# A change to a kernel

A Trainium2 kernel in raw Bass. Each change is traced through the code before it is run; then its result is given, and at the end why.

## The inputs

From the reference program:

~~~python
kernel_name = 'mk_audio_tower_d1_tok_aud1d512_r4_2ed2b3'
~~~

The reference program's inputs, by name, type and shape:

~~~text
x: float32 [64, 5000]
L0_tok_weight: float32 [16, 5000, 128]
L0_tok_bias: float32 [16, 128]
L0_tok_mask: float32 [5000, 128]
L0_attn_W_dq: float32 [128, 64]
L0_attn_W_uq: float32 [64, 128]
L0_attn_W_qr: float32 [64, 16]
L0_attn_W_dkv: float32 [128, 85]
L0_attn_W_ukv: float32 [85, 256]
L0_attn_W_kr: float32 [128, 16]
L0_attn_W_o: float32 [128, 128]
L0_attn_q_ln_g: float32 [64]
L0_attn_q_ln_b: float32 [64]
L0_attn_kv_ln_g: float32 [85]
L0_attn_kv_ln_b: float32 [85]
L0_ffn_gate_w: float32 [64, 128]
L0_ffn_w1: float32 [64, 128, 64]
L0_ffn_w3: float32 [64, 128, 64]
L0_ffn_w2: float32 [64, 64, 128]
L0_ffn_sw1: float32 [128, 128]
L0_ffn_sw3: float32 [128, 128]
L0_ffn_sw2: float32 [128, 128]
~~~

## The kernel

This version passes the check below. Parts that the changes do not touch are left out, as marked.

~~~python
import math
from contextlib import ExitStack
from itertools import islice
import numpy as np
import concourse.bass as bass
from concourse import mybir
ALU = mybir.AluOpType
ACT = mybir.ActivationFunctionType
AX = mybir.AxisListType
F32 = mybir.dt.float32
BF16 = mybir.dt.bfloat16
U32 = mybir.dt.uint32
I32 = mybir.dt.int32
P = 128
B, S, G, D = 64, 16, 5000, 128
NCH = 2 * B * (S // 2) // P
GC = G // P
GREM = G - GC * P
UC = GC // 3
UNITS = 6
RING = 2 * UNITS
NH, DH, R = 8, 16, 2
DK = DH + R
QP, KVP, RD = D // 2, 2 * D // 3, D // 8
E, H = 64, 64
SLOTS, SLOTS2 = 64, 32
NCH1 = 5
DIRECT = NCH - 2
ROWS = (E * SLOTS, E * SLOTS2)
PAIRS = E // 2
PG = 4
GROUPS1, GROUPS = ROWS[0] // (PG * P), sum(ROWS) // (PG * P)
ROUTE_SCALE = 2.5
CAP = 256
GATHERED_EARLY = 4
WREM = 16
LEAD = 3
SCATTERED = {4: (0,), 5: (1,), 6: (2, 3), 7: (4,)}
HELD = 4
POOL_SHARE = (3, 3)
VECTOR_SHARE = (2, 1, 1, 1, 1)
EPS = 1e-5
NEG = -3.0e38
SCALE = 1.0 / math.sqrt(DK)
FAR = 100000.0
C_ID, C_IOTA, C_COS, C_SIN, C_PAR, C_W = 0, 128, 192, 208, 224, 226
C_QKV = 2 * P
M_BEFORE, M_UPTO, M_SAME, M_W = 0, P, 2 * P, 3 * P
def EXPERTS(g):
    slots = SLOTS if g < GROUPS1 else SLOTS2
    count = PG * P // slots
    return (g if g < GROUPS1 else g - GROUPS1) * count, count, slots
def X_BANK(i):
    return (0, 3, 4, 6, 0)[i]
def T_BANK(g):
    return 2 if g < GROUPS1 else (0, 2)[g % 2]
def U_BANK(g):
    return 5 if g == 1 else 1 if g < GROUPS1 else (1, 5)[g % 2]
def M_BANK(g):
    return 4 if g < GROUPS1 else (3, 4)[g % 2]
def Y_BANK(g):
    return 7 if g < GROUPS1 else (7, 6)[g % 2]
def A_BANK(j):
    return {NCH - 2: 0, NCH - 1: 5}.get(j, 6)
def MASK_BANK(t):
    return (5, 7, 2)[t]
def SPLIT(t):
    return HELD + (2, 2, 4)[t]
def QUARTER(t, n):
    edges = (0, HELD, SPLIT(t), 10, UC)
    return edges[n], edges[n + 1]
def MID_TILE(g):
    return g % 2 + (0 if g < GROUPS1 else 2)
def shape_constants():
    c = np.zeros((P, C_W), np.float32)
    c[:, C_ID:C_ID + P] = np.eye(P)
    c[:, C_IOTA:C_IOTA + E] = np.arange(E)
    c[:, C_COS:C_COS + S] = np.cos(np.arange(S))
    c[:, C_SIN:C_SIN + S] = np.sin(np.arange(S))
    c[:, C_PAR:C_PAR + 2] = np.arange(P)[:, None] // SLOTS == np.arange(2)[None]
    return c
def order_masks():
    half, batch = np.arange(P) // B, np.arange(P) % B
    m = np.zeros((P, M_W), np.float32)
    m[:, M_BEFORE:M_BEFORE + P] = batch[:, None] < batch[None, :]
    m[:, M_UPTO:M_UPTO + P] = batch[:, None] <= batch[None, :]
    m[:, M_SAME:M_SAME + P] = batch[:, None] * 2 + half[:, None] < batch[None, :] * 2 + half[None, :]
    return m
def tower_kernel(nc, x, tok_w, tok_b, tok_mask, W_dq, W_uq, W_qr, W_dkv, W_ukv, W_kr, W_o,
                 q_ln_g, q_ln_b, kv_ln_g, kv_ln_b, gate_w, w1, w3, w2, sw1, sw3, sw2, consts, masks, out):
    with ExitStack() as ctx:
        def sb(name, shape, dt=F32):
            return ctx.enter_context(nc.sbuf_tensor(name, shape, dt))
        def sem(name):
            return ctx.enter_context(nc.semaphore(name))
        xs_dram, ys_dram = ([nc.dram_tensor(f"expert_{name}_{r + 1}", (ROWS[r], D), F32, kind="Internal").ap()
                             for r in range(2)] for name in ("inputs", "outputs"))
        bank = [ctx.enter_context(nc.psum_tensor(f"bank{i}", [P, 512], F32)) for i in range(8)]
# ... lines 99 to 105 left out
        ltri = sb("ltri", [P, P], BF16)
        ones = sb("ones", [P, P], BF16)
        wproj = sb("wproj", [P, QP + KVP])
        wuq = sb("wuq", [P, D])
        wukv = sb("wukv", [P, 2 * D])
        lnp = sb("lnp", [P, 4])
        woT = sb("woT", [P, D])
        gwT = sb("gwT", [P, E])
        rope_in = sb("rope_in", [P, 2, RD])
        wkr = sb("wkr", [P, S, R, NH])
        wqr = sb("wqr", [P, S, R, NH])
        half = sb("half", [P, 2])
        shift = sb("shift", [P, 2])
        offset = sb("offset", [P, 2])
        hres = sb("hres", [P, NCH, D])
        xf = sb("xf", [P, NCH, D])
        xfT = sb("xfT", [P, NCH * P])
        xnT = sb("xnT", [P, P])
        oT = sb("oT", [P, P])
        stats = sb("stats", [P, 4, 6])
        warm = sb("warm", [P, 1])
        mv = sb("mv", [P, 4, 2])
        rstd = sb("rstd", [P, 4])
        qkn = sb("qkn", [P, QP + KVP])
        cqT = sb("cqT", [P, P])
        ckvT = sb("ckvT", [P, P])
# ... lines 132 to 139 left out
        topi = sb("topi", [P, NCH, 8], U32)
# ... lines 141 to 145 left out
        rank = sb("rank", [P, 2])
        slot = sb("slot", [P, NCH, 2])
# ... lines 148 to 150 left out
        def ring_view(a, n):
            return ring[:, a:a + n]
# ... lines 153 to 177 left out
        def far(j):
            return bank[A_BANK(j)][:, 2 * P:2 * P + 2]
        def raw(j):
            return bank[A_BANK(j)][:, 0:(2 * j + 2) * NH]
        def o_raw(j):
            return bank[A_BANK(j)][:, P:P + D]
        more = [bank[1][:, 0:2 * D], bank[1][:, 2 * D:4 * D], bank[4][:]]
        query = bank[3][:, C_QKV:C_QKV + D].rearrange("p (h d) -> p h d", d=DH)
        query_rope = bank[3][:, C_QKV + D:C_QKV + D + RD].rearrange("p (r h) -> p h r", r=R)
        ident = cst[:, C_ID:C_ID + P]
        iota = cst[:, C_IOTA:C_IOTA + E]
        s_x, s_cst, s_rem, s_mrem = sem("x_in"), sem("cst_in"), sem("rem_in"), sem("mrem_in")
        s_pw, s_qw, s_tw, s_sw = sem("proj_w_in"), sem("qkv_w_in"), sem("turned_w_in"), sem("shared_w_in")
        s_mask = [sem(f"mask_in{t}") for t in range(3)]
        s_ring = [sem(f"ring_in{i}") for i in range(RING)]
        s_w13, s_w2 = sem("w13_in"), sem("w2_in")
        s_xs = [sem(f"xs_in{i}") for i in range(GROUPS // 2)]
        s_ones, s_onesx, s_ltri, s_zsrc, s_zero = (sem("ones_set"), sem("ones_row_set"), sem("ltri_set"),
                                                   sem("zero_source"), [sem("slots_zeroed_1"), sem("slots_zeroed_2")])
        s_xTp, s_xTs, s_wTp, s_wT, s_rope = (sem("x_transposed"), sem("xT_copied"), sem("w_transposed"),
                                             sem("wT_copied"), sem("rope_turned"))
        s_masked, s_pmask, s_remm, s_tok = sem("piece_masked"), sem("unit_masked_pool"), sem("rem_masked"), sem("third_summed")
        s_held = sem("mask_held")
        s_hres = sem("h_kept")
        s_var_h, s_var_qk, s_var_h2 = sem("variance_h"), sem("variance_qk"), sem("variance_h2")
        s_rstd_h, s_rstd_qk, s_rstd_h2 = sem("rstd_h"), sem("rstd_qk"), sem("rstd_h2")
        s_off = sem("norm_offset")
        s_xn, s_xnT, s_xnTs, s_proj = sem("xn"), sem("xn_transposed"), sem("xnT_copied"), sem("projected")
        s_qkn, s_qkT, s_qkTs, s_qkv, s_kv = (sem("qk_normed"), sem("qk_transposed"), sem("qkT_copied"), sem("qkv"),
                                             sem("qkv_copied"))
        s_prod, s_v = sem("keys_times_query"), sem("values")
        s_sc, s_p, s_o, s_oT, s_oTs, s_att = (sem("scores"), sem("probs"), sem("heads"), sem("o_transposed"),
                                              sem("oT_copied"), sem("attended"))
        s_xf, s_xfT, s_xfTs, s_gate = sem("xf"), sem("xf_transposed"), sem("xfT_copied"), sem("gate_logits")
        s_sel, s_rank, s_slot, s_scat = (sem("selected"), sem("ranked"), sem("slots"),
                                                  [sem("scattered_1"), sem("scattered_2")])
        s_top, s_exp, s_gidx = sem("top2"), sem("top2_exp"), sem("gather_slots")
# ... lines 215 to 228 left out
        s_dve, s_pool = sem("vector_chain"), sem("gpsimd_chain")
        tw = tok_w[:, 0:GC * P, :].rearrange("e (p c) n -> e p (c n)", c=GC)
        tm = tok_mask[0:GC * P, :].rearrange("(p c) n -> p (c n)", c=GC)
        def both(j, t, a, b):
            r = (j % 2) * UNITS + 2 * t
            return ring[:, r * UC * D:(r + 2) * UC * D].rearrange("p (u f) -> p u f", u=2)[:, :, a * D:b * D]
        def unit(j, q, a=0, b=UC):
            r = (j % 2) * UNITS + q
            return ring[:, (r * UC + a) * D:(r * UC + b) * D]
        block = ctx.enter_context(nc.Block())
        @block.sync
        def _(sp):
            for j in range(NCH):
                for q in range(UNITS):
# ... lines 243 to 256 left out
                    if j == 1 and q == UNITS - 1:
                        sp.dma_start(wproj[:, 0:QP], W_dq).then_inc(s_pw, 16)
                        sp.dma_start(wproj[:, QP:QP + KVP], W_dkv).then_inc(s_pw, 16)
                        sp.dma_start(rope_in[:, 0, :], W_kr).then_inc(s_pw, 16)
                        sp.dma_start(rope_in[0:QP, 1, :], W_qr).then_inc(s_pw, 16)
                        sp.dma_start(wuq[0:QP, :], W_uq).then_inc(s_qw, 16)
                        sp.dma_start(wukv[0:KVP, :], W_ukv).then_inc(s_qw, 16)
                        for i, (v, n) in enumerate(((q_ln_g, QP), (q_ln_b, QP), (kv_ln_g, KVP), (kv_ln_b, KVP))):
                            sp.dma_start(lnp[0:n, i:i + 1], v.rearrange("(n a) -> n a", a=1)).then_inc(s_qw, 16)
# ... lines 266 to 272 left out
            def load_w2(par, rows, pairs):
                a, b = rows
                sp.dma_start(w2p[64 * par + a:64 * par + b, pairs[0]:pairs[1]],
                             w2[par + 2 * pairs[0]:2 * pairs[1]:2, a:b].rearrange("i h d -> h i d")).then_inc(s_w2, 16)
# ... lines 277 to 279 left out
            def load_slots(r, i):
                t = 8 * i - (PG * GROUPS1 if r else 0)
                sp.dma_start(xs[:, 8 * i:8 * i + 8, :],
                             xs_dram[r][P * t:P * (t + 8), :].rearrange("(i p) d -> p i d", p=P)).then_inc(s_xs[i], 16)
            def store_group(g):
                r, t = (0, PG * g) if g < GROUPS1 else (1, PG * (g - GROUPS1))
                sp.wait_ge(s_ys, g + 1)
                sp.dma_start(ys_dram[r][P * t:P * (t + PG), :].rearrange("(i p) d -> p i d", p=P),
                             ys[:, PG * g:PG * g + PG, :]).then_inc(s_yout[r], 16)
# ... lines 289 to 304 left out
            def write_out():
                for i in range(NCH // 2):
                    sp.wait_ge(s_fin, 2 * i + 2)
                    for par in range(2):
                        sp.dma_start(out[:, 4 * i + par:4 * i + 4:2, :],
                                     fin[64 * par:64 * par + 64, 2 * i:2 * i + 2, :]).then_inc(s_out, 16)
# ... lines 311 to 321 left out
        def _(pool):
# ... lines 323 to 328 left out
            def root(s_var, n, a, b, s_rstd):
                pool.wait_ge(s_var, n)
                pool.tensor_tensor(rstd[:, a:b], mv[:, a:b, 1], half[:, 0:b - a], ALU.pow).then_inc(s_rstd, 1)
            pieces = iter([(j, q) for j in range(NCH) for q in range(UNITS)])
            def mask_pieces(n):
                for j, q in islice(pieces, n):
                    pool.wait_ge(s_ring[(j % 2) * UNITS + q], 16 * (j // 2 + 1))
                    if j == 0:
                        pool.wait_ge(s_mask[q // 2], 16)
                    m = (q // 2) * UC
                    pool.tensor_tensor(unit(j, q, SPLIT(q // 2), UC), unit(j, q, SPLIT(q // 2), UC), mask[:, (m + SPLIT(q // 2)) * D:(m + UC) * D],
                                       ALU.mult).then_inc(s_pmask, 1)
            def root_h(j):
                root(s_var_h, j + 1, 0, 1, s_rstd_h)
            def root_qk(j):
                root(s_var_qk, j + 1, 1, 3, s_rstd_qk)
            def root_h2(j):
                root(s_var_h2, j + 1, 3, 4, s_rstd_h2)
            def scatter(j):
                if j == 0:
                    pool.wait_ge(s_zero[0], 32)
                if j == NCH1:
                    pool.wait_ge(s_zero[1], 16)
                pool.wait_ge(s_slot, j + 1)
                for k in range(2):
                    pool.indirect_dma_start(
                        out=xs_dram[j // NCH1], out_offset=bass.IndirectOffsetOnAxis(ap=s_idx[:, j, k:k + 1], axis=0),
                        in_=xf[:, j, :], in_offset=None, bounds_check=ROWS[j // NCH1] - 1, oob_is_err=False).then_inc(s_scat[j // NCH1], 16)
            for c in range(NCH):
                b, d = c - 2, c - 3
# ... lines 359 to 368 left out
            def mid(g):
                pool.wait_ge(s_sil, g + 1)
                if g >= 2:
                    pool.wait_ge(s_t2, g - 1)
                pool.tensor_tensor(hm[g % 2].rearrange("p i (a h) -> p i a h", a=2),
                                   sil[g % 2].rearrange("p i (a h) -> p i a h", a=1).to_broadcast([P, PG, 2, H]),
                                   gt[g % 2].rearrange("p i (a h) -> p i a h", a=2), ALU.mult).then_inc(s_hm, 1)
            pool.wait_ge(s_held, 4)
            pool.wait_ge(s_masked, 6)
# ... lines 378 to 397 left out
            def gather(j):
                r = j // NCH1
                for k in range(2):
                    pool.indirect_dma_start(
                        out=yg[:, 2 * j + k, :], out_offset=None, in_=ys_dram[r],
                        in_offset=bass.IndirectOffsetOnAxis(ap=g_idx[:, j, k:k + 1], axis=0),
                        bounds_check=ROWS[r] - 1, oob_is_err=False).then_inc(s_yg[j], 16)
            pool.wait_ge(s_gidx, 2)
            pool.wait_ge(s_yout[0], 16 * GROUPS1)
# ... lines 407 to 415 left out
        def _(act):
            act.dma_start(cst[:], consts).then_inc(s_cst, 16)
            def hold_mask(t):
                act.wait_ge(s_mask[t], 16)
                act.copy(bank[MASK_BANK(t)][:], mask[:, t * UC * D:(t * UC + HELD) * D]).then_inc(s_held, 1)
            hold_mask(0)
            hold_mask(1)
            for i in range(5):
                act.wait_ge(s_xTp, i + 1)
                w = min(8, GC - 8 * i) * B
                act.copy(xT[:, 512 * i:512 * i + w], bank[X_BANK(i)][:, 0:w]).then_inc(s_xTs, 1)
            act.wait_ge(s_onesx, 1)
            act.copy(xrem[0:GREM, :], bank[X_BANK(4)][0:GREM, 448:512]).then_inc(s_xTs, 1)
            hold_mask(2)
            act.wait_ge(s_xTs, 6)
            for t in range(3):
                last = act.copy(more[t], mask[:, (t * UC + HELD) * D:(t * UC + SPLIT(t)) * D])
            last.then_inc(s_held, 1)
            def keep_h(j):
                act.wait_ge(s_tok, 3 * j + 3)
                act.copy(hres[:, j, :], bank[0][:, 0:D]).then_inc(s_hres, 1)
            offsets = [0]
            def norm(out, v, i):
                act.mul(offset[:, i:i + 1], shift[:, i:i + 1], rstd[:, 3 * i:3 * i + 1]).then_inc(s_off, 1)
                offsets[0] += 1
                act.wait_ge(s_off, offsets[0])
                return act.activation(out, v, ACT.Identity, bias=offset[:, i:i + 1], scale=rstd[:, 3 * i:3 * i + 1])
            def norm_h(j):
                act.wait_ge(s_rstd_h, j + 1)
                if j >= 1:
                    act.wait_ge(s_qkT, j)
                norm(xn, hres[:, j, :], 0).then_inc(s_xn, 1)
            def norm_xf(j):
                act.wait_ge(s_rstd_h2, j + 1)
                norm(xf[:, j, :], hres[:, j, :], 1).then_inc(s_xf, 1)
            def copy_xnT(j):
                act.wait_ge(s_xnT, j + 1)
                act.copy(xnT[:], bank[3][:, 0:P]).then_inc(s_xnTs, 1)
            def copy_qkv(j):
                turned_qk(j)
                heads_k(j)
                heads_v(j)
            def turned_qk(j):
                act.wait_ge(s_qkT, j + 1)
                act.activation(cqT[0:QP, :], bank[3][0:QP, 0:P], ACT.Identity, bias=lnp[0:QP, 1:2], scale=lnp[0:QP, 0:1])
                act.activation(ckvT[0:KVP, :], bank[3][0:KVP, P:2 * P], ACT.Identity,
                               bias=lnp[0:KVP, 3:4], scale=lnp[0:KVP, 2:3]).then_inc(s_qkTs, 1)
            def heads_k(j):
                act.wait_ge(s_qkv, j + 1)
                act.copy(kcat[:, 2 * j:2 * j + 2, :, DH:DK].rearrange("p a h r -> p a r h"),
                         bank[3][:, C_QKV + D + RD:C_QKV + D + 3 * RD].rearrange("p (a r h) -> p a r h", a=2, r=R))
                if j >= DIRECT:
                    act.copy(qcat[:, :, 0:DH], query)
                    act.copy(qcat[:, :, DH:DK], query_rope)
                act.copy(kcat[:, 2 * j:2 * j + 2, :, 0:DH],
                         bank[3][:, 0:2 * D].rearrange("p (a h d) -> p a h d", a=2, d=DH)).then_inc(s_kv, 1)
            def heads_v(j):
                act.wait_ge(s_v, j + 1)
                act.copy(vcat[:, :, 2 * j:2 * j + 2].rearrange("p f a -> p a f"),
                         bank[3][:, 0:2 * D].rearrange("p (a f) -> p a f", a=2)).then_inc(s_kv, 1)
            def probs(j):
                n = 2 * j + 2
                act.wait_ge(s_sc, j + 1)
                act.activation(raw(j), sc[:, 0:n * NH], ACT.Exp, scale=SCALE).then_inc(s_p, 1)
            def copy_oT(j):
                act.wait_ge(s_oT, j + 1)
                act.copy(oT[:], bank[A_BANK(j)][:, 0:P]).then_inc(s_oTs, 1)
            def copy_xfT(j):
                act.wait_ge(s_xfT, j + 1)
                act.copy(xfT[:, P * j:P * j + P], bank[A_BANK(j)][:, 256:384]).then_inc(s_xfTs, 1)
            for c in range(NCH):
                a, b, d = c - 1, c - 2, c - 3
                if c == 2:
                    act.wait_ge(s_qw, 16 * 6)
                if c == 2:
                    act.wait_ge(s_wTp, 1)
                    act.copy(woT[:], bank[6][:, 0:D]).then_inc(s_wT, 1)
                    act.copy(gwT[:], bank[6][:, D:D + E]).then_inc(s_wT, 1)
                if a >= 0:
                    keep_h(a)
                if c == 3:
                    act.wait_ge(s_zsrc, 1)
                    for i in range(2):
                        act.dma_start(xs_dram[0].rearrange("(p r) d -> p (r d)", p=P)[:, 2048 * i:2048 * (i + 1)],
                                      zeros).then_inc(s_zero[0], 16)
                if c == 5:
                    act.dma_start(xs_dram[1].rearrange("(p r) d -> p (r d)", p=P), zeros).then_inc(s_zero[1], 16)
                if d >= 0:
                    copy_oT(d)
                if b >= 0:
                    copy_xnT(b)
                if d >= 0:
                    norm_xf(d)
                    copy_xfT(d)
                if b >= 0:
                    copy_qkv(b)
                if c == NCH - 1:
                    norm_h(a)
                    copy_xnT(a)
                if b >= 0:
                    probs(b)
                if 0 <= a < NCH - 2:
                    norm_h(a)
            def copy_xsT(g):
                act.wait_ge(s_t1, g + 1)
                if g >= 2:
                    act.wait_ge(s_m1, g - 1)
                act.copy(xsT[g % 2], bank[T_BANK(g)][:]).then_inc(s_xsT, 1)
            def silu(g):
                act.wait_ge(s_m1, g + 1)
                if g >= 2:
                    act.wait_ge(s_hm, g - 1)
                both = bank[U_BANK(g)][:].rearrange("p (i f) -> p i f", f=2 * H)
                if g < GROUPS1:
                    for par in range(2):
                        act.activation(gt[g % 2][:, :, H * par:H * par + H], both[:, :, H:2 * H], ACT.Identity,
                                       scale=cst[:, C_PAR + par:C_PAR + par + 1])
                act.activation(sil[g % 2], both[:, :, 0:H], ACT.Silu).then_inc(s_sil, 1)
            def copy_midT(g):
                act.wait_ge(s_t2, g + 1)
                if g >= 2:
                    act.wait_ge(s_m2, g - 1)
                act.copy(hT[g % 2], bank[M_BANK(g)][:]).then_inc(s_hT, 1)
            def copy_y(g):
                act.wait_ge(s_m2, g + 1)
                act.copy(ys[:, PG * g:PG * g + PG, :], bank[Y_BANK(g)][:].rearrange("p (i d) -> p i d", d=D)).then_inc(s_ys, 1)
            def silu_shared(i):
                act.wait_ge(s_sh1, i + 1)
                if i == 1:
                    act.wait_ge(s_shs, 1)
                act.activation(ssil, bank[1][:], ACT.Silu).then_inc(s_ssil, 1)
            def score_exp(first, last):
                act.wait_ge(s_top, last)
                act.activation(ew[:, 0, first:last], top[:, first:last, 0:2], ACT.Exp, scale=-1.0).then_inc(s_exp, 1)
            j, k, l = NCH - 3, NCH - 2, NCH - 1
            keep_h(l)
            score_exp(0, NCH1)
            turned_qk(k)
            norm_h(l)
            heads_k(k)
            copy_oT(j)
            heads_v(k)
            copy_xsT(0)
            copy_xnT(l)
            copy_xsT(1)
            probs(k)
            silu(0)
            turned_qk(l)
            norm_xf(j)
            silu(1)
            copy_xsT(2)
            copy_xfT(j)
            heads_k(l)
            heads_v(l)
            copy_midT(0)
            copy_xsT(3)
            silu(2)
            copy_oT(k)
            copy_midT(1)
            copy_y(0)
# ... lines 576 to 621 left out
            with act.If(full == 1):
                with act.Fori(0, PAIRS) as i:
                    for j in range(NCH):
# ... lines 625 to 627 left out
                        act.wait_ge(s_ft, i * NCH + (j + 1))
                        act.copy(f_midT, bank[1][:, 0:P]).then_inc(s_fT, 1)
        @block.tensor
        def _(pe):
            pe.wait_ge(s_cst, 16)
            pe.wait_ge(s_x, 16)
            for c in range(GC):
# ... lines 635 to 637 left out
                if c % 8 == 7:
                    last.then_inc(s_xTp, 1)
            pe.transpose(bank[X_BANK(4)][0:GREM, 448:512], xst[:, GC * P:G], ident[0:B, 0:B]).then_inc(s_xTp, 1)
            pe.wait_ge(s_xTs, 6)
            def sum_genes(j, n):
# ... lines 643 to 649 left out
                if n == 0 and j >= 1:
                    pe.wait_ge(s_hres, j)
                for c in range(a, b):
                    for par in range(2):
# ... lines 654 to 664 left out
            def turn_xn(j):
                pe.wait_ge(s_xn, j + 1)
                if j >= 1:
                    pe.wait_ge(s_kv, 2 * j)
                if 1 <= j <= DIRECT:
                    pe.wait_ge(s_prod, j)
                pe.transpose(bank[3][:, 0:P], xn, ident).then_inc(s_xnT, 1)
            def project(j):
                pe.wait_ge(s_xnTs, j + 1)
                pe.matmul(bank[3][:, C_QKV:C_QKV + QP + KVP], xnT[:], wproj[:], start=True, stop=True).then_inc(s_proj, 1)
            def turn_qk(j):
                pe.wait_ge(s_qkn, j + 1)
                pe.transpose(bank[3][0:QP, 0:P], qkn[:, 0:QP], ident)
                pe.transpose(bank[3][0:KVP, P:2 * P], qkn[:, QP:], ident).then_inc(s_qkT, 1)
            def qkv(j):
                pe.wait_ge(s_qkTs, j + 1)
# ... lines 681 to 689 left out
                for par in range(2):
                    for hf in range(2):
                        last = pe.matmul(bank[3][64 * hf:64 * hf + 64, D * par:D * par + D],
                                         ckvT[0:KVP, 64 * par:64 * par + 64], wukv[0:KVP, 0:D], start=True, stop=True)
                last.then_inc(s_qkv, 1)
            def values(j):
                pe.wait_ge(s_kv, 2 * j + 1)
                for par in range(2):
                    for hf in range(2):
                        last = pe.matmul(bank[3][64 * hf:64 * hf + 64, D * par:D * par + D],
                                         ckvT[0:KVP, 64 * par:64 * par + 64], wukv[0:KVP, D:2 * D], start=True, stop=True)
                last.then_inc(s_v, 1)
            def turn_o(j):
                pe.wait_ge(s_o, j + 1)
                if 1 <= j < NCH - 2:
                    pe.wait_ge(s_slot, j)
                pe.transpose(bank[A_BANK(j)][:, 0:P], o[:], ident).then_inc(s_oT, 1)
            def attend(j):
                pe.wait_ge(s_oTs, j + 1)
                pe.matmul(bank[A_BANK(j)][:, P:P + D], oT[:], woT[:], start=True, stop=True).then_inc(s_att, 1)
            def turn_xf(j):
                pe.wait_ge(s_xf, j + 1)
                pe.transpose(bank[A_BANK(j)][:, 256:384], xf[:, j, :], ident).then_inc(s_xfT, 1)
            def gate(j):
                pe.wait_ge(s_xfTs, j + 1)
                pe.matmul(bank[A_BANK(j)][:, 384:384 + E], xfT[:, P * j:P * j + P], gwT[:], start=True, stop=True).then_inc(s_gate, 1)
            def rank_tokens(j):
                pe.wait_ge(s_sel, j + 1)
                pe.wait_ge(s_top, j + 1)
                first = 0 if j < NCH1 else NCH1
                last = pe.matmul(bank[A_BANK(j)][:, 448:448 + E], ltri[:], msel[:, j], start=True, stop=(j == first))
                for i in range(first, j):
                    last = pe.matmul(bank[A_BANK(j)][:, 448:448 + E], ones[:], msel[:, i], start=False, stop=(i == j - 1))
                last.then_inc(s_rank, 1)
            for c in range(NCH):
                b, d = c - 2, c - 3
                if c == 2:
                    pe.wait_ge(s_tw, 32)
                    pe.transpose(bank[6][:, 0:D], wo, ident)
                    pe.transpose(bank[6][:, D:D + E], gw[0:E, :], ident[0:E, 0:E]).then_inc(s_wTp, 1)
                    pe.wait_ge(s_wT, 2)
                    pe.wait_ge(s_ltri, 1)
# ... lines 732 to 766 left out
            def turn_xs(g):
                if g % 2 == 0:
                    pe.wait_ge(s_xs[g // 2], 16)
                if g >= 1:
                    pe.wait_ge(s_xsT, g if g <= GROUPS1 else g - 1)
                for i in range(PG):
                    last = pe.transpose(bank[T_BANK(g)][:, i * P:(i + 1) * P], xs[:, PG * g + i, :], ident)
                last.then_inc(s_t1, 1)
# ... lines 775 to 791 left out
            def turn_mid(g):
                pe.wait_ge(s_hm, g + 1)
                if g >= 1:
                    pe.wait_ge(s_hT, g if g <= GROUPS1 else g - 1)
                if g == GROUPS1:
                    pe.wait_ge(s_kv, 2 * NCH)
                for i in range(PG):
                    last = pe.transpose(bank[M_BANK(g)][:, i * P:(i + 1) * P], hm[MID_TILE(g)][:, i, :], ident)
                last.then_inc(s_t2, 1)
# ... lines 801 to 905 left out
            with pe.If(full == 1):
# ... lines 907 to 915 left out
                with pe.Fori(0, PAIRS) as i:
                    for j in range(NCH):
                        pe.wait_ge(s_facc, i * NCH + (j + 1))
                        pe.matmul(bank[0][:, 0:4 * H], xfT[:, P * j:P * j + P],
                                  w13[:].rearrange("p e a h -> p (e a h)")[:, bass.ds(i * (4 * H), 4 * H)],
                                  start=True, stop=True).then_inc(s_f1, 1)
                        pe.wait_ge(s_fmid, i * NCH + (j + 1))
                        pe.transpose(bank[1][:, 0:P], f_mid, ident).then_inc(s_ft, 1)
                        pe.wait_ge(s_fT, i * NCH + (j + 1))
                        pe.matmul(bank[2][:, 0:D], f_midT, w2p[:].rearrange("p i d -> p (i d)")[:, bass.ds(i * D, D)],
                                  start=True, stop=True).then_inc(s_f2, 1)
        @block.vector
        def _(dve):
            chain = [0]
            def mark(ins):
                chain[0] += 1
                ins.then_inc(s_dve, 1)
            def marked():
                dve.wait_ge(s_dve, chain[0])
            def then(ins):
                mark(ins)
                marked()
            dve.memset(ones[:], 1.0).then_inc(s_ones, 1)
            dve.memset(xrem[0:GREM + 1, :], 1.0).then_inc(s_onesx, 1)
            def turn_rope():
                dve.wait_ge(s_cst, 16)
                dve.wait_ge(s_pw, 64)
                for n, w, wr in ((P, wkr, 0), (QP, wqr, 1)):
# ... lines 944 to 956 left out
                    dve.tensor_tensor(w[0:n, :, 0, :], w[0:n, :, 0, :], tmp, ALU.subtract)
                    dve.tensor_tensor(w[0:n, :, 1, :], w[0:n, :, 1, :], tmp2, ALU.add).then_inc(s_rope, 1)
            pieces = iter([(j, t, held) for j in range(NCH) for t in range(3) for held in (1, 0)])
            def mask_pieces(n):
                for j, t, held in islice(pieces, n):
                    a, b = (0, HELD) if held else (HELD, SPLIT(t))
                    if held:
                        for q in (2 * t, 2 * t + 1):
                            dve.wait_ge(s_ring[(j % 2) * UNITS + q], 16 * (j // 2 + 1))
                        if j == 0:
                            dve.wait_ge(s_held, t + 1)
                            dve.wait_ge(s_mask[t], 16)
                        m = bank[MASK_BANK(t)][:]
                    elif j == 0:
                        m = mask[:, (t * UC + a) * D:(t * UC + b) * D]
                    else:
                        dve.wait_ge(s_held, 4)
                        m = more[t]
                    dve.tensor_tensor(both(j, t, a, b), both(j, t, a, b),
                                      m.rearrange("p (u f) -> p u f", u=1).to_broadcast([P, 2, (b - a) * D]),
                                      ALU.mult).then_inc(s_masked, 1)
            def aggregate(a, b, s_var):
                for i in range(a, b):
                    mark(dve.bn_aggr(mv[:, i, :], stats[:, i, :]))
                marked()
                if i in (0, 3):
                    dve.tensor_scalar(shift[:, i // 3:i // 3 + 1], mv[:, i, 0:1], -1.0, None, ALU.mult)
                dve.tensor_scalar(mv[:, a:b, 1], mv[:, a:b, 1], EPS, None, ALU.add).then_inc(s_var, 1)
            def norm(out, v, i):
                return dve.tensor_scalar(out, v, mv[:, i, 0:1], rstd[:, i:i + 1], ALU.subtract, ALU.mult)
            def over_keys(q, n):
                return q.rearrange("p (a h) d -> p a h d", a=1).to_broadcast([P, n, NH, q.shape[2]])
            def scores(j):
                n, f = 2 * j + 2, NH * DK
                dve.wait_ge(s_kv, 2 * j + 2 if j < DIRECT else 2 * j + 1)
                keys, pr = kcat[:, 0:n], prod[:, 0:n * f].rearrange("p (s h d) -> p s h d", h=NH, d=DK)
                if j < DIRECT:
                    main, turned = query, query_rope
                else:
                    main, turned = qcat[:, :, 0:DH], qcat[:, :, DH:DK]
                mark(dve.tensor_tensor(pr[:, :, :, 0:DH], keys[:, :, :, 0:DH], over_keys(main, n), ALU.mult))
                dve.tensor_tensor(pr[:, :, :, DH:DK], keys[:, :, :, DH:DK], over_keys(turned, n), ALU.mult).then_inc(s_prod, 1)
                dve.wait_ge(s_prod, j + 1)
                marked()
                if j == NCH - 1:
                    dve.wait_ge(s_sil, 2)
                then(dve.tensor_reduce(raw(j).rearrange("p (h s) -> p s h", h=NH),
                                       prod[:, 0:n * f].rearrange("p (s h d) -> p s h d", h=NH, d=DK), AX.X, ALU.add))
                then(dve.memset(raw(j)[0:64].rearrange("p (h s) -> p h s", h=NH)[:, :, n - 1:n], NEG))
            def less_max(j):
                n = 2 * j + 2
                sv = raw(j).rearrange("p (h s) -> p h s", h=NH)
                then(dve.tensor_reduce(mx[:, 0, :], sv, AX.X, ALU.max))
                dve.tensor_tensor(sc[:, 0:n * NH].rearrange("p (h s) -> p h s", h=NH), sv,
                                  mx[:, 0, :].rearrange("p (h a) -> p h a", a=1).to_broadcast([P, NH, n]),
                                  ALU.subtract).then_inc(s_sc, 1)
            def weigh_values(j):
                n = 2 * j + 2
                dve.wait_ge(s_p, j + 1)
                dve.wait_ge(s_kv, 2 * j + 2)
                mark(dve.tensor_reduce(mx[:, 1, :], raw(j).rearrange("p (h s) -> p h s", h=NH), AX.X, ALU.add))
                then(dve.tensor_tensor(prod[:, 0:n * D].rearrange("p (h d s) -> p h d s", d=DH, s=n),
                                       vcat[:, :, 0:n].rearrange("p (h d) s -> p h d s", d=DH),
                                       raw(j).rearrange("p (h a s) -> p h a s", h=NH, a=1).to_broadcast([P, NH, DH, n]),
                                       ALU.mult))
                mark(dve.reciprocal(mx[:, 2, :], mx[:, 1, :]))
            def sum_heads(j):
                n = 2 * j + 2
                then(dve.tensor_reduce(o_raw(j), prod[:, 0:n * D].rearrange("p (f s) -> p f s", f=D), AX.X, ALU.add))
                dve.tensor_tensor(o[:].rearrange("p (h d) -> p h d", d=DH), o_raw(j).rearrange("p (h d) -> p h d", d=DH),
                                  mx[:, 2, :].rearrange("p (h a) -> p h a", a=1).to_broadcast([P, NH, DH]), ALU.mult).then_inc(s_o, 1)
            def heads(j):
                weigh_values(j)
                sum_heads(j)
            def stats_h(j):
                dve.wait_ge(s_hres, j + 1)
                then(dve.bn_stats(stats[:, 0, :], hres[:, j, :]))
                aggregate(0, 1, s_var_h)
            def stats_qk(j):
                dve.wait_ge(s_proj, j + 1)
                mark(dve.bn_stats(stats[:, 1, :], bank[3][:, C_QKV:C_QKV + QP]))
                mark(dve.bn_stats(stats[:, 2, :], bank[3][:, C_QKV + QP:C_QKV + QP + KVP]))
                marked()
                aggregate(1, 3, s_var_qk)
            def norm_qk(j):
                dve.wait_ge(s_rstd_qk, j + 1)
                norm(qkn[:, 0:QP], bank[3][:, C_QKV:C_QKV + QP], 1)
                norm(qkn[:, QP:], bank[3][:, C_QKV + QP:C_QKV + QP + KVP], 2).then_inc(s_qkn, 1)
            def add_attended(j):
                dve.wait_ge(s_att, j + 1)
                then(dve.tensor_tensor(hres[:, j, :], hres[:, j, :], bank[A_BANK(j)][:, P:P + D], ALU.add))
                then(dve.bn_stats(stats[:, 3, :], hres[:, j, :]))
                aggregate(3, 4, s_var_h2)
            def choose(j):
                dve.wait_ge(s_gate, j + 1)
                logits = bank[A_BANK(j)][:, 384:384 + E]
                then(dve.max(top[:, j, :], logits))
                dve.tensor_scalar(msel[:, j], logits, top[:, j, 1:2], None, ALU.is_ge).then_inc(s_sel, 1)
                dve.max_index(topi[:, j, :], top[:, j, :], logits).then_inc(s_top, 1)
            def place(j):
                dve.wait_ge(s_rank, j + 1)
                dve.wait_ge(s_top, j + 1)
                for k in range(2):
                    mark(dve.scalar_tensor_tensor(rjunk[:, k], iota, topi[:, j, k:k + 1], bank[A_BANK(j)][:, 448:448 + E],
                                                  ALU.is_equal, ALU.mult, accum_out=rank[:, k:k + 1]))
                marked()
                slots = float(SLOTS if j < NCH1 else SLOTS2)
                for k in range(2):
                    mark(dve.tensor_scalar(slot[:, j, k:k + 1], topi[:, j, k:k + 1], slots, rank[:, k:k + 1], ALU.mult, ALU.add))
                mark(dve.tensor_scalar(far(j), rank[:], slots, FAR, ALU.is_ge, ALU.mult))
                marked()
                dve.tensor_tensor(s_idx[:, j, :], slot[:, j, :], far(j), ALU.add).then_inc(s_slot, 1)
            def gather_slots(r, first, last):
                dve.tensor_scalar(g_idx[:, first:last], slot[:, first:last], float(ROWS[r] - 1), None, ALU.min).then_inc(s_gidx, 1)
            mask_pieces(LEAD)
            for c in range(NCH):
                a, b, d = c - 1, c - 2, c - 3
                mask_pieces(VECTOR_SHARE[0])
                if d >= 0:
                    add_attended(d)
                if b >= 0:
                    stats_qk(b)
                if c == 1:
                    turn_rope()
                mask_pieces(VECTOR_SHARE[1])
                if c == 0:
                    dve.wait_ge(s_rem, 32)
                    dve.wait_ge(s_mrem, 16)
                    dve.tensor_tensor(wrem[0:GREM], wrem[0:GREM],
                                      mrem[0:GREM, :].rearrange("p (a n) -> p a n", a=1).to_broadcast([GREM, S, D]),
                                      ALU.mult).then_inc(s_remm, 1)
                if b >= 0:
                    norm_qk(b)
                mask_pieces(VECTOR_SHARE[2])
                if d >= 0:
                    choose(d)
                mask_pieces(VECTOR_SHARE[3])
                if d >= 0:
                    place(d)
                if a >= 0:
                    stats_h(a)
                if b >= 0:
                    scores(b)
                mask_pieces(VECTOR_SHARE[4])
                if b >= 0:
                    less_max(b)
                if b >= 0 and c < NCH - 1:
                    heads(b)
            def shared_mid(i):
                dve.wait_ge(s_ssil, i + 1)
                dve.tensor_tensor(shs, ssil, bank[5][:], ALU.mult).then_inc(s_shs, 1)
            def add_shared(i):
                dve.wait_ge(s_sh2, i + 1)
                hv = hres[:, 4 * i:4 * i + 4, :].rearrange("p j d -> p (j d)")
                dve.tensor_tensor(hv, hv, bank[7][:], ALU.add).then_inc(s_shared, 1)
            def mid(g):
                slots = EXPERTS(g)[2]
                dve.wait_ge(s_sil, g + 1)
                dve.wait_ge(s_t2, g - 1)
                for r in range(P // slots):
                    rows, half = slice(slots * r, slots * (r + 1)), r % 2 * H
                    last = dve.tensor_tensor(hm[MID_TILE(g)][rows, :, half:half + H], sil[g % 2][rows],
                                             bank[U_BANK(g)][rows].rearrange("p (i f) -> p i f", f=2 * H)[:, :, H:2 * H], ALU.mult)
                last.then_inc(s_hm, 1)
            def weights(first, last):
                n = slice(first, last)
                dve.wait_ge(s_exp, 1 if first == 0 else 2)
                then(dve.tensor_scalar(ew[:, 1, n], ew[:, 0, n], 1.0, None, ALU.add))
                then(dve.reciprocal(ew[:, 2, n], ew[:, 1, n]))
                then(dve.scalar_tensor_tensor(ew[:, 0, n, 0], ew[:, 2, n, 0], 1e-20, ew[:, 2, n, 1], ALU.add, ALU.add))
                then(dve.reciprocal(ew[:, 0, n, 1], ew[:, 0, n, 0]))
                for i in range(2):
                    mark(dve.scalar_tensor_tensor(wts[:, n, i], ew[:, 2, n, i], ROUTE_SCALE, ew[:, 0, n, 1], ALU.mult, ALU.mult))
                marked()
            def combine(j):
                dve.wait_ge(s_yg[j], 32)
                dve.wait_ge(s_shared, j // 4 + 1)
                then(dve.scalar_tensor_tensor(fin[:, j, :], yg[:, 2 * j, :], wts[:, j, 0:1], hres[:, j, :], ALU.mult, ALU.add))
                dve.scalar_tensor_tensor(fin[:, j, :], yg[:, 2 * j + 1, :], wts[:, j, 1:2], fin[:, j, :],
                                         ALU.mult, ALU.add).then_inc(s_fin, 1)
            j, k, l = NCH - 3, NCH - 2, NCH - 1
            stats_qk(k)
            stats_h(l)
            norm_qk(k)
            heads(j)
            scores(k)
            less_max(k)
            stats_qk(l)
            add_attended(j)
            norm_qk(l)
            heads(k)
            scores(l)
            less_max(l)
            choose(j)
            add_attended(k)
            heads(l)
            place(j)
            choose(k)
            add_attended(l)
            place(k)
            gather_slots(0, 0, NCH1)
            weights(0, NCH1)
# ... lines 1159 to 1167 left out
            then(dve.scalar_tensor_tensor(flag[:, 0:1], flag[:, 1:2], float(SLOTS // SLOTS2), flag[:, 0:1], ALU.mult, ALU.max))
            dve.tensor_scalar(flag_i[:], flag[:, 0:1], float(SLOTS), None, ALU.is_gt).then_inc(s_flag, 1)
            dve.wait_ge(s_hmz, 2)
            dve.wait_ge(s_hm, GROUPS1)
# ... lines 1172 to 1181 left out
            with dve.If(full == 1):
                dve.wait_ge(s_fm, 16)
                mark(dve.tensor_copy(m_bf, m_in))
                for j in range(NCH):
                    then(dve.tensor_scalar(pick, iota, topi[:, j, 0:1], None, ALU.is_equal))
                    dve.scalar_tensor_tensor(sel_bf[:, j, :], iota, topi[:, j, 1:2], pick, ALU.is_equal, ALU.add).then_inc(s_fsel, 1)
                    dve.wait_ge(s_fsel, j + 1)
                for j in range(NCH):
# ... lines 1190 to 1197 left out
                    dve.wait_ge(s_fpos, j + 1)
                    dve.scalar_tensor_tensor(gates[:, j, :], bank[6][:, 0:E], float(CAP), pick, ALU.is_lt, ALU.mult).then_inc(s_fgate, 1)
                dve.wait_ge(s_out, 16 * NCH)
                dve.wait_ge(s_fgate, NCH)
                dve.tensor_copy(fin[:], hres[:]).then_inc(s_facc, 1)
                with dve.Fori(0, PAIRS) as i:
                    for j in range(NCH):
                        dve.wait_ge(s_fsil, i * NCH + (j + 1))
                        dve.tensor_tensor(f_mid.rearrange("p (a h) -> p a h", h=H), f_sil,
                                          bank[0][:, 0:4 * H].rearrange("p (a f) -> p a f", a=2)[:, :, H:2 * H],
                                          ALU.mult).then_inc(s_fg, 1)
                        dve.wait_ge(s_fg, i * NCH + (j + 1))
                        gj = gates[:, j, bass.ds(i * 2, 2)].rearrange("p (a b) -> p a b", b=1)
                        dve.tensor_tensor(f_mid.rearrange("p (a h) -> p a h", h=H), f_mid.rearrange("p (a h) -> p a h", h=H),
                                          gj.to_broadcast([P, 2, H]), ALU.mult).then_inc(s_fmid, 1)
                        dve.wait_ge(s_f2, i * NCH + (j + 1))
                        dve.tensor_tensor(fin[:, j, :], fin[:, j, :], bank[2][:, 0:D], ALU.add).then_inc(s_facc, 1)
_INS = ['x', 'L0_tok_weight', 'L0_tok_bias', 'L0_tok_mask', 'L0_attn_W_dq', 'L0_attn_W_uq', 'L0_attn_W_qr', 'L0_attn_W_dkv',
        'L0_attn_W_ukv', 'L0_attn_W_kr', 'L0_attn_W_o', 'L0_attn_q_ln_g', 'L0_attn_q_ln_b', 'L0_attn_kv_ln_g',
        'L0_attn_kv_ln_b', 'L0_ffn_gate_w', 'L0_ffn_w1', 'L0_ffn_w3', 'L0_ffn_w2', 'L0_ffn_sw1', 'L0_ffn_sw3', 'L0_ffn_sw2']
_OUTS = [((B, S, D), 'float32')]
def kernel(**inputs):
# ... lines 1220 to 1225 left out
    for name in _INS:
        a = _np.ascontiguousarray(inputs[name])
        arrays[f"in_{name}_dram"] = a
        args.append(nc.dram_tensor(f"in_{name}_dram", a.shape, _mybir.dt.from_np(a.dtype), kind="ExternalInput").ap())
    for name, c in (("consts_dram", shape_constants()), ("masks_dram", order_masks())):
        arrays[name] = c
        args.append(nc.dram_tensor(name, c.shape, _mybir.dt.from_np(c.dtype), kind="ExternalInput").ap())
    for i, (shape, dtype) in enumerate(_OUTS):
        dt = _mybir.dt.from_np(_np.dtype(dtype))
        args.append(nc.dram_tensor(f"out_{i}_dram", shape, dt, kind="ExternalOutput").ap())
# ... lines 1236 to 1240 left out
~~~

## The check

Each version is built for the chip and then run in the instruction-level simulator with its race detector on. The run must end, and the outputs must be finite and agree with the reference within bounds. A version can fail by a data race, a semaphore race, a deadlock, NaN or inf, wrong values, a read of memory that it has not written, or a refusal by the build. The simulator fills memory that was never written with NaN and refuses most reads of bytes that still belong to an earlier tile.

## Change 1, to the kernel above

~~~diff
--- before.py
+++ after.py
@@ -115,8 +115,8 @@
         wkr = sb("wkr", [P, S, R, NH])
         wqr = sb("wqr", [P, S, R, NH])
         half = sb("half", [P, 2])
-        shift = sb("shift", [P, 2])
-        offset = sb("offset", [P, 2])
+        shift = sb("shift", [P, 4])
+        offset = sb("offset", [P, 4])
         hres = sb("hres", [P, NCH, D])
         xf = sb("xf", [P, NCH, D])
         xfT = sb("xfT", [P, NCH * P])
@@ -198,7 +198,7 @@
                                              sem("wT_copied"), sem("rope_turned"))
         s_masked, s_pmask, s_remm, s_tok = sem("piece_masked"), sem("unit_masked_pool"), sem("rem_masked"), sem("third_summed")
         s_held = sem("mask_held")
-        s_hres = sem("h_kept")
+        s_hres, s_kept = sem("h_kept"), sem("attended_kept")
         s_var_h, s_var_qk, s_var_h2 = sem("variance_h"), sem("variance_qk"), sem("variance_h2")
         s_rstd_h, s_rstd_qk, s_rstd_h2 = sem("rstd_h"), sem("rstd_qk"), sem("rstd_h2")
         s_off = sem("norm_offset")
@@ -436,18 +436,30 @@
                 act.copy(hres[:, j, :], bank[0][:, 0:D]).then_inc(s_hres, 1)
             offsets = [0]
             def norm(out, v, i):
-                act.mul(offset[:, i:i + 1], shift[:, i:i + 1], rstd[:, 3 * i:3 * i + 1]).then_inc(s_off, 1)
+                act.mul(offset[:, i:i + 1], shift[:, i:i + 1], rstd[:, i:i + 1]).then_inc(s_off, 1)
                 offsets[0] += 1
                 act.wait_ge(s_off, offsets[0])
-                return act.activation(out, v, ACT.Identity, bias=offset[:, i:i + 1], scale=rstd[:, 3 * i:3 * i + 1])
+                return act.activation(out, v, ACT.Identity, bias=offset[:, i:i + 1], scale=rstd[:, i:i + 1])
+            def norm_qk(j):
+                act.wait_ge(s_rstd_qk, j + 1)
+                for i in (1, 2):
+                    act.mul(offset[:, i:i + 1], shift[:, i:i + 1], rstd[:, i:i + 1]).then_inc(s_off, 1)
+                offsets[0] += 2
+                act.wait_ge(s_off, offsets[0])
+                for i, (x, y) in ((1, (0, QP)), (2, (QP, QP + KVP))):
+                    last = act.activation(qkn[:, x:y], bank[3][:, C_QKV + x:C_QKV + y], ACT.Identity,
+                                          bias=offset[:, i:i + 1], scale=rstd[:, i:i + 1])
+                last.then_inc(s_qkn, 1)
             def norm_h(j):
                 act.wait_ge(s_rstd_h, j + 1)
                 if j >= 1:
                     act.wait_ge(s_qkT, j)
                 norm(xn, hres[:, j, :], 0).then_inc(s_xn, 1)
             def norm_xf(j):
+                act.wait_ge(s_var_h2, j + 1)
+                act.copy(hres[:, j, :], bank[A_BANK(j)][:, P:P + D]).then_inc(s_kept, 1)
                 act.wait_ge(s_rstd_h2, j + 1)
-                norm(xf[:, j, :], hres[:, j, :], 1).then_inc(s_xf, 1)
+                norm(xf[:, j, :], bank[A_BANK(j)][:, P:P + D], 3).then_inc(s_xf, 1)
             def copy_xnT(j):
                 act.wait_ge(s_xnT, j + 1)
                 act.copy(xnT[:], bank[3][:, 0:P]).then_inc(s_xnTs, 1)
@@ -506,6 +518,9 @@
                     copy_xnT(b)
                 if d >= 0:
                     norm_xf(d)
+                if b >= 0:
+                    norm_qk(b)
+                if d >= 0:
                     copy_xfT(d)
                 if b >= 0:
                     copy_qkv(b)
@@ -550,8 +565,9 @@
             j, k, l = NCH - 3, NCH - 2, NCH - 1
             keep_h(l)
             score_exp(0, NCH1)
+            norm_qk(k)
+            norm_h(l)
             turned_qk(k)
-            norm_h(l)
             heads_k(k)
             copy_oT(j)
             heads_v(k)
@@ -560,6 +576,7 @@
             copy_xsT(1)
             probs(k)
             silu(0)
+            norm_qk(l)
             turned_qk(l)
             norm_xf(j)
             silu(1)
@@ -706,7 +723,9 @@
                 pe.transpose(bank[A_BANK(j)][:, 0:P], o[:], ident).then_inc(s_oT, 1)
             def attend(j):
                 pe.wait_ge(s_oTs, j + 1)
-                pe.matmul(bank[A_BANK(j)][:, P:P + D], oT[:], woT[:], start=True, stop=True).then_inc(s_att, 1)
+                pe.wait_ge(s_hres, j + 1)
+                pe.matmul(bank[A_BANK(j)][:, P:P + D], oT[:], woT[:], start=True, stop=False)
+                pe.matmul(bank[A_BANK(j)][:, P:P + D], ident, hres[:, j, :], start=False, stop=True).then_inc(s_att, 1)
             def turn_xf(j):
                 pe.wait_ge(s_xf, j + 1)
                 pe.transpose(bank[A_BANK(j)][:, 256:384], xf[:, j, :], ident).then_inc(s_xfT, 1)
@@ -979,11 +998,8 @@
                 for i in range(a, b):
                     mark(dve.bn_aggr(mv[:, i, :], stats[:, i, :]))
                 marked()
-                if i in (0, 3):
-                    dve.tensor_scalar(shift[:, i // 3:i // 3 + 1], mv[:, i, 0:1], -1.0, None, ALU.mult)
+                dve.tensor_scalar(shift[:, a:b], mv[:, a:b, 0], -1.0, None, ALU.mult)
                 dve.tensor_scalar(mv[:, a:b, 1], mv[:, a:b, 1], EPS, None, ALU.add).then_inc(s_var, 1)
-            def norm(out, v, i):
-                return dve.tensor_scalar(out, v, mv[:, i, 0:1], rstd[:, i:i + 1], ALU.subtract, ALU.mult)
             def over_keys(q, n):
                 return q.rearrange("p (a h) d -> p a h d", a=1).to_broadcast([P, n, NH, q.shape[2]])
             def scores(j):
@@ -1038,14 +1054,9 @@
                 mark(dve.bn_stats(stats[:, 2, :], bank[3][:, C_QKV + QP:C_QKV + QP + KVP]))
                 marked()
                 aggregate(1, 3, s_var_qk)
-            def norm_qk(j):
-                dve.wait_ge(s_rstd_qk, j + 1)
-                norm(qkn[:, 0:QP], bank[3][:, C_QKV:C_QKV + QP], 1)
-                norm(qkn[:, QP:], bank[3][:, C_QKV + QP:C_QKV + QP + KVP], 2).then_inc(s_qkn, 1)
             def add_attended(j):
                 dve.wait_ge(s_att, j + 1)
-                then(dve.tensor_tensor(hres[:, j, :], hres[:, j, :], bank[A_BANK(j)][:, P:P + D], ALU.add))
-                then(dve.bn_stats(stats[:, 3, :], hres[:, j, :]))
+                then(dve.bn_stats(stats[:, 3, :], bank[A_BANK(j)][:, P:P + D]))
                 aggregate(3, 4, s_var_h2)
             def choose(j):
                 dve.wait_ge(s_gate, j + 1)
@@ -1061,8 +1072,7 @@
                                                   ALU.is_equal, ALU.mult, accum_out=rank[:, k:k + 1]))
                 marked()
                 slots = float(SLOTS if j < NCH1 else SLOTS2)
-                for k in range(2):
-                    mark(dve.tensor_scalar(slot[:, j, k:k + 1], topi[:, j, k:k + 1], slots, rank[:, k:k + 1], ALU.mult, ALU.add))
+                mark(dve.scalar_tensor_tensor(slot[:, j, :], topi[:, j, 0:2], slots, rank[:], ALU.mult, ALU.add))
                 mark(dve.tensor_scalar(far(j), rank[:], slots, FAR, ALU.is_ge, ALU.mult))
                 marked()
                 dve.tensor_tensor(s_idx[:, j, :], slot[:, j, :], far(j), ALU.add).then_inc(s_slot, 1)
@@ -1085,8 +1095,6 @@
                     dve.tensor_tensor(wrem[0:GREM], wrem[0:GREM],
                                       mrem[0:GREM, :].rearrange("p (a n) -> p a n", a=1).to_broadcast([GREM, S, D]),
                                       ALU.mult).then_inc(s_remm, 1)
-                if b >= 0:
-                    norm_qk(b)
                 mask_pieces(VECTOR_SHARE[2])
                 if d >= 0:
                     choose(d)
@@ -1107,6 +1115,7 @@
                 dve.tensor_tensor(shs, ssil, bank[5][:], ALU.mult).then_inc(s_shs, 1)
             def add_shared(i):
                 dve.wait_ge(s_sh2, i + 1)
+                dve.wait_ge(s_kept, 4 * i + 4)
                 hv = hres[:, 4 * i:4 * i + 4, :].rearrange("p j d -> p (j d)")
                 dve.tensor_tensor(hv, hv, bank[7][:], ALU.add).then_inc(s_shared, 1)
             def mid(g):
@@ -1137,13 +1146,11 @@
             j, k, l = NCH - 3, NCH - 2, NCH - 1
             stats_qk(k)
             stats_h(l)
-            norm_qk(k)
             heads(j)
             scores(k)
             less_max(k)
             stats_qk(l)
             add_attended(j)
-            norm_qk(l)
             heads(k)
             scores(l)
             less_max(l)
~~~

### Trace

1. The diff, hunk by hunk.
 - `shift` and `offset` grow from [P,2] to [P,4].
 - A new semaphore, `s_kept`, is added.
 - ACT `norm` now indexes `rstd[:, i:i+1]`. A new ACT `norm_qk` writes `qkn` from bank 3. `norm_xf` copies bank `A_BANK(j)` columns 128:256 to `hres` and normalises from PSUM with i = 3.
 - ACT order: `norm_qk(b)` goes between `norm_xf(d)` and `copy_xfT(d)`. The tail has `norm_qk(k)`, `norm_h(l)`, `turned_qk(k)`, and later `norm_qk(l)`.
 - PE `attend` waits on `s_hres` and adds an identity matmul of `hres`.
 - DVE `aggregate` writes `shift[:, a:b]`. DVE `norm` and `norm_qk` are removed, and `add_attended` takes statistics from PSUM.
 - `place` uses one `scalar_tensor_tensor` for both slots.
 - `add_shared` waits on `s_kept`.

2. Constants: NCH = 2·64·8/128 = 8, so DIRECT = 6 and GROUPS1 = 4096/512 = 8. `A_BANK` is 6 for j = 0..5, 0 for j = 6 and 5 for j = 7. In the tail j, k, l = 5, 6, 7.

3. Are the indices right? The old `norm(…,1)` used `rstd[:, 3:4]`; the new call passes 3 and reads `rstd[:, 3:4]`. Call 0 is unchanged. `root_qk` writes columns 1:3, which `norm_qk` reads as 1 and 2. `shift[:, a:b]` is written for (0,1), (1,3) and (3,4), so all four columns exist before they are read. The source `mv[:, a:b, 0]` and the destination are both [P, b−a].

4. Is `shift` complete when ACT reads it? `marked()` closes the `bn_aggr` writes. The `shift` write is then followed on the same DVE queue by the `mv` add carrying `then_inc(s_var, 1)`. VectorE is strict FIFO in the Trainium skill's PSUM page, though that page's neighbour warns about same-engine reads of fresh data. The reader here is ACT, two semaphores later (`s_var_qk`, then `s_rstd_qk`), behind an increment from a later instruction of a one-at-a-time pipe. The pipe empties before the next op starts, so the write has passed.

5. Overwriting `shift[:, 1:3]` for chunk j+1: `stats_qk(j+1)` waits `s_proj >= j+2`. That comes from `project(j+1)` after `s_xnTs >= j+2`, whose `copy_xnT(j+1)` sits after `norm_qk(j)` on ACT. For j = 5, `copy_xnT(6)` runs at c = 7 after `norm_qk(5)`. For j = 6, `copy_xnT(7)` follows `norm_qk(6)` in the tail. The same chain protects `mv[:, 1:3]` and `rstd[:, 1:3]`, whose DVE wait on `s_rstd_qk` was removed. For column 3, `stats` of j+1 waits `s_att >= j+2`, which needs `copy_oT(j+1)`, issued after `norm_xf(j)` in the loop and, for 5 then 6, in the tail.

6. `offset` and `s_off`: `norm_qk` issues two increments, adds 2 to `offsets[0]`, and waits for the total. Only ACT increments `s_off`. After one `norm_h` and one `norm_qk` the count is 3 and the wait is 3, so no wait is met by another's increment.

7. Does `norm_qk` share bank 3 safely? The DVE `bn_stats` reads are complete before `s_var_qk` (through `marked()`), then Pool raises `s_rstd_qk`, then ACT reads. PE's `turn_qk` writes columns 0:256 only after `s_qkn >= j+1`, raised by the second activation. DVE's direct query read of chunk j−1 is closed by `pe.wait_ge(s_prod, j)` in `turn_xn(j)`. Overwriting `qkn` for j+1 is behind ACT's own `wait_ge(s_qkT, j + 1)` in `turned_qk(j)`, or in `norm_h(7)` for j = 6 (`s_qkT >= 7`).

8. Moved `norm_h(l)`: it waits `s_rstd_h >= 8` and `s_qkT >= 7`. The latter is `turn_qk(6)`, fed by `norm_qk(6)` just before it on ACT. DVE does `stats_qk(6)`, `stats_h(7)` without intervening waits on ACT beyond `keep_h(7)`, already issued. `turn_xn(7)` waits `s_kv >= 14`, so bank 3 is not overwritten before `turned_qk(6)`. No cycle.

9. Loop at c = 5 (a, b, d = 4, 3, 2): ACT does `copy_oT(2)`, `copy_xnT(3)`, `norm_xf(2)`, `norm_qk(3)`, `copy_xfT(2)`. DVE does `add_attended(2)`, `stats_qk(3)`, then `choose(2)`. `norm_qk(3)` needs `project(3)`, whose input `copy_xnT(3)` is already done, while `gate(2)` now needs ACT past `norm_qk(3)`. A cycle would arise only if PE issued `gate(2)` before `project(3)`; those PE lines and Pool's loop lines are left out. Nothing printed shows that order.

10. Tail `norm_qk(7)`: it needs `stats_qk(7)` on DVE, after `heads(5)`, `scores(6)`, `less_max(6)`. These need `probs(5)`, from the loop, and `heads_k(6)`, issued earlier on ACT. `scores(6)` waits `s_kv >= 13`. `copy_xnT(7)` is also earlier. It stands immediately before `turned_qk(7)`, which depended on the same result, so no new circular wait appears.

11. `attend`: the first matmul has `start=True, stop=False`, the second `start=False, stop=True`, same region, consecutive on PE. The bits set by the first make the second add; in the Trainium skill's PSUM account a matmul without `first_mm` accumulates where the bit is set. `ident` [P,128] transposed times `hres[:, j, :]` [P,128] gives `hres`. `s_hres >= j+1` covers `keep_h(j)`, two iterations earlier.

12. Do ACT reads of bank 6 collide with DVE or PE? After `s_var_h2`, DVE's next bank 6 use is `choose(d)`, which waits `s_gate(d)` behind `turn_xf(d)`, which waits `s_xf`. `scores(b)` and `sum_heads(b)`, which overwrite `raw` and `o_raw`, follow `choose(d)`. PE's `turn_o(j+1)` waits `s_slot >= j+1`. In the tail, `norm_xf(5)` in bank 6 meets DVE `heads(6)` in bank 0 and `scores(7)` in bank 5. `norm_xf(6)` in bank 0 meets `heads(7)` in bank 5 and `place(5)` in bank 6. Different banks each time.

13. Bank 0 reuse by `turn_xs(8)` needs the second slot region, scattered only after the later `s_slot` values. Bank 5 takes group 1 before `raw(7)`, fenced by `wait_ge(s_sil, 2)`. The shared-expert PE lines are left out, but `norm_xf(7)` precedes `gate(7)`, so it does not extend bank 5's use past the earlier last reader.

14. `hres` rewritten by ACT: PE's read finished before `s_att`, then DVE, then `s_var_h2`. `stats_h(j)` is earlier on DVE. The later DVE read-modify-write waits `s_kept >= 4` and `>= 8`, exactly the copies of chunks 0..3 and 4..7. The `xf` activation reads PSUM, not the fresh `hres`, so no ACT read-after-write arises.

15. `place`: `topi[:, j, 0:2]` and `rank[:]` are both [P,2]; topi·slots + rank is the old value. Both accumulator outputs are closed by `marked()`. The inputs lie in SBUF, and a U32 input converts as before. Each `mark` counts one increment, so the chain total stays right.

16. Forecast: the order and values hold in the printed code. The riskiest new access is ACT reading bank 6 in `norm_xf`, closed by `act.wait_ge(s_var_h2, j + 1)` before it and `pe.wait_ge(s_xf, j + 1)` after it. The remaining doubt is the unprinted PE order in step 9. A pass is expected.

Verdict before the run: it passes the check (chance of passing: 83 in 100).

### Result

The version passed the check. It also gave the right result on a Trainium2 chip.

## Why change 1 passed

A near version failed with a data race:

~~~text
PsumBankConflict: PSUM bank conflict (core 0): Activation READ(bank6) and the earlier DVE READ(bank6) both use PSUM bank 6, partitions 0-31, and nothing orders them: the earlier instruction is DVE instruction #64 and engine Activation is only synchronized with DVE instructions through #61.
Prior Instruction I-2874 : DVE BNStats wait:S[attended]>=1 out=[dt.float32@stats_set+18:[[24, 128], [1, 6]]] in=[dt.float32@bank6_set+128:[[512, 128], [1, 128]]]  update:S[vector_chain]++1
Current Instruction I-596 : ACT TensorCopy wait:S[attended]>=1 out=[dt.float32@hres_set:[[1024, 128], [1, 128]]] in=[dt.float32@bank6_set+128:[[512, 128], [1, 128]]]  update:S[attended_kept]++1
~~~

From that version to this one:

~~~diff
--- before.py
+++ after.py
@@ -457,5 +457,5 @@
                 norm(xn, hres[:, j, :], 0).then_inc(s_xn, 1)
             def norm_xf(j):
-                act.wait_ge(s_att, j + 1)
+                act.wait_ge(s_var_h2, j + 1)
                 act.copy(hres[:, j, :], bank[A_BANK(j)][:, P:P + D]).then_inc(s_kept, 1)
                 act.wait_ge(s_rstd_h2, j + 1)
~~~

The likeliest break was the new ACT copy in `norm_xf`, which reads `bank[A_BANK(j)][:, P:P + D]` while DVE's `bn_stats` in `add_attended` reads the same columns. `s_att` releases both readers, so it orders neither against the other.

The line that keeps it right is `act.wait_ge(s_var_h2, j + 1)`. DVE raises `s_var_h2` on the last instruction of `aggregate(3, 4, s_var_h2)`, after `then(dve.bn_stats(...))` has waited on its own chain, so the statistics read is finished before ACT touches the bank.

The near version differs only in waiting on `s_att` there. Its message names that pair: DVE `BNStats` I-2874 and `ACT TensorCopy` I-596, both waiting `S[attended]>=1`, both reading `bank6_set+128`, with ACT synchronised only through DVE #61 while the read is #64. The later activation already waited on `s_rstd_h2`; the copy stood before that wait.

The deciding rule is in the message and the Trainium skill's PSUM page alike: two engines may not access one bank and quadrant at once, reads against reads included. On trn2 that page measures a collision error and wrong data. The near version on a chip: not run.

After the read, `choose(d)` returns DVE to bank 6 only behind `s_gate`, which depends on `s_xf`.

The trace in hindsight. Step 12 decided it, and the last step named the very line the near version lacked.

Step 4 is false in "The pipe empties before the next op starts, so the write has passed". The VectorE page says a next op that is not held starts earlier, and that the drain is not a data-visibility fence. What orders `shift` is the `s_var` increment on a later instruction of the strict-FIFO queue; that a completed later instruction covers the earlier write is an inference.

Step 9's "only" is too narrow: a Pool order with `scatter(2)` before `root_qk(3)` would close a cycle too, since `scatter(2)` waits on `s_slot` behind `gate(2)`. Step 9 rests partly on left-out PE and Pool lines and step 13 on left-out PE lines; the tail positions of `norm_xf(6)` and `copy_oT(7)` in steps 5 and 12 rest on left-out ACT lines. The pass settles step 9's deadlock doubt; the simulator and chip runs both gave right values.

To carry over. When an engine's read moves from an SBUF copy to the PSUM bank itself, check every other engine reading that bank: a semaphore that releases both readers orders neither, so one of them needs a wait that follows from the other's finished read, either on a semaphore the other reader raises after its read, as `s_var_h2` here, or on one raised behind a wait for that, as `s_rstd_qk` in `norm_qk`.
